# A change to a kernel

A Trainium2 kernel in Tile. Each change is traced through the code before it is run; then its result is given, and at the end why.

## The inputs

From the reference program:

~~~python
kernel_name = 'mk_cond_resid_d2_seqx_r2_08221c'
_drawn_inputs = setup_inputs
def setup_inputs(seed: int=0):
    np.random.seed(seed)
    _w = jnp.asarray
    def _rec_inputs():
        import jax
        import jax.numpy as jnp
        _rk = jax.random.key(seed)
        x = -0.0003929 + 0.9999 * jax.random.normal(jax.random.fold_in(_rk, 1), (4, 1024, 1024), jnp.float32)
        _lenS = 1024 - jax.random.randint(jax.random.fold_in(_rk, 7), (4,), 0, max(1, 1024 // 4) + 1, jnp.int32)
        _lenS2 = 1024 - jax.random.randint(jax.random.fold_in(_rk, 8), (4,), 0, max(1, 1024 // 4) + 1, jnp.int32)
        cond_2048 = 0.00782532 + 1.00527 * jax.random.normal(jax.random.fold_in(_rk, 11), (4, 1024), jnp.float32)
        return (x, cond_2048)
    x, cond_2048 = _rec_inputs()
    def _L0_cond_setup():
        import jax, jax.numpy as jnp
        import numpy as np
        HEADS = 16
        EPS = 1e-06
        def _rms_norm(x, g):
            xf = x.astype(jnp.float32)
            y = xf * jax.lax.rsqrt(jnp.mean(xf * xf, axis=-1, keepdims=True) + EPS)
            return y.astype(x.dtype) * g
        key = jax.random.key(seed)
        ks = jax.random.split(key, 6)
        b, n, dim, emb_dim = (4, 1024, 1024, 1024)
        d_head = dim // HEADS
        return {'x': jax.random.normal(ks[0], (b, n, dim), jnp.float32), 'emb': jax.random.normal(ks[1], (b, 1, emb_dim), jnp.float32), 'W_emb': jax.random.normal(ks[2], (emb_dim, 2 * dim), jnp.float32) * emb_dim ** (-0.5), 'b_emb': jnp.zeros((2 * dim,), jnp.float32), 'g_norm': jnp.ones((dim,), jnp.float32), 'W_qkv': jax.random.normal(ks[3], (dim, 3 * dim), jnp.float32) * dim ** (-0.5), 'g_q': jnp.ones((d_head,), jnp.float32), 'g_k': jnp.ones((d_head,), jnp.float32), 'W_out': jax.random.normal(ks[4], (dim, dim), jnp.float32) * dim ** (-0.5)}
    _L0_cond_all = _L0_cond_setup()
    _L0_cond_in = {k: v for k, v in _L0_cond_all.items() if k in ('W_emb', 'b_emb', 'g_norm', 'W_qkv', 'g_q', 'g_k', 'W_out')}
    del _L0_cond_all
    def _L1_cond_setup():
        import jax, jax.numpy as jnp
        import numpy as np
        key = jax.random.key(seed)
        k1, k2, k3 = jax.random.split(key, 3)
        B, L, D, K = (4, 2048, 1024, 4)
        x = jax.random.normal(k1, (B, L, D), dtype=jnp.float32)
        w = jax.random.normal(k2, (K, 1, D), dtype=jnp.float32) * 0.1
        b = jax.random.normal(k3, (D,), dtype=jnp.float32) * 0.1
        return {'x': x, 'w': w, 'b': b}
    _L1_cond_all = _L1_cond_setup()
    _L1_cond_in = {k: v for k, v in _L1_cond_all.items() if k in ('b',)}
    del _L1_cond_all
    return {'x': x, 'cond_2048': cond_2048, 'L0_cond_W_emb': _L0_cond_in['W_emb'], 'L0_cond_b_emb': _L0_cond_in['b_emb'], 'L0_cond_g_norm': _L0_cond_in['g_norm'], 'L0_cond_W_qkv': _L0_cond_in['W_qkv'], 'L0_cond_g_q': _L0_cond_in['g_q'], 'L0_cond_g_k': _L0_cond_in['g_k'], 'L0_cond_W_out': _L0_cond_in['W_out'], 'L1_cond_b': _L1_cond_in['b']}
def setup_inputs(seed=0):
    import zlib
    import numpy as np
    out = dict(_drawn_inputs(seed))
    spreads = {'L0_cond_b_emb': (0.0, 0.1),
     'L0_cond_g_norm': (1.0, 0.578),
     'L0_cond_g_q': (1.0, 0.6),
     'L0_cond_g_k': (1.0, 0.6)}
    factors = {}
    for name, (base, spread) in spreads.items():
        noise = np.random.default_rng([zlib.crc32(name.encode()), seed]).standard_normal(out[name].shape)
        drawn = base * np.exp(spread * noise) if base else spread * noise
        out[name] = jnp.asarray(drawn.astype(out[name].dtype))
    for name, factor in factors.items():
        out[name] = (out[name] * factor).astype(out[name].dtype)
    return out
~~~

## The kernel

This version passes the check below. Lines that stand in the diff are not repeated here, as marked.

~~~python
import math
from contextlib import ExitStack
import concourse.bass as bass
import concourse.tile as tile
from concourse import mybir
from concourse.masks import make_identity
from concourse._compat import with_exitstack
F32 = mybir.dt.float32
AF = mybir.ActivationFunctionType
ALU = mybir.AluOpType
AX = mybir.AxisListType
P = 128
HEADS = 16
EPS = 1e-06
@with_exitstack
def kernel_body(
    ctx: ExitStack,
    tc: tile.TileContext,
    x: bass.AP,
    cond: bass.AP,
    w_emb: bass.AP,
    b_emb: bass.AP,
    g_norm: bass.AP,
    w_qkv: bass.AP,
    g_q: bass.AP,
    g_k: bass.AP,
    w_out: bass.AP,
    conv_b: bass.AP,
    out: bass.AP,
):
    nc = tc.nc
    B, N, DIM = x.shape
    D = DIM // HEADS
    NJ = DIM // P
    NT = N // P
    HN = N // 2
# ... lines 37 to 52 stand in the diff
        turn[0] ^= 1
        if turn[0]:
            nc.scalar.copy(dst, src)
        else:
# ... lines 57 to 66 stand in the diff
    rows = const.tile([NR, P], F32, name="rows")
    nc.sync.dma_start(rows[R_COND:R_G, :], cond.rearrange("k (j p) -> (k j) p", p=P))
    nc.sync.dma_start(rows[R_G:R_CB, :], g_norm.rearrange("(j p) -> j p", p=P))
    nc.sync.dma_start(rows[R_CB:R_BE, :], conv_b.rearrange("(j p) -> j p", p=P))
    nc.sync.dma_start(rows[R_BE:R_GQ, :], b_emb.rearrange("(j p) -> j p", p=P))
    for i, g in enumerate((g_q, g_k)):
        for h in range(2):
            nc.sync.dma_start(rows[R_GQ + i : R_GQ + i + 1, h * D : (h + 1) * D], g.rearrange("(o d) -> o d", o=1))
    cols_ps = ps_t.tile([P, 512], F32, tag="t", name="cols_ps")
    nc.tensor.transpose(cols_ps[:, :NR], rows, ident[:NR, :NR])
    cols = const.tile([P, NR], F32, name="cols")
    nc.vector.tensor_copy(cols, cols_ps[:, :NR])
# ... lines 79 to 91 stand in the diff
                mod_ps[:, c, :], we[:, k, :], condT[:, k, :], start=(k == 0), stop=(k == NJ - 1)
            )
    mod = const.tile([P, 2 * NJ, B], F32, name="mod")
    nc.vector.tensor_add(
        mod, mod_ps, cols[:, R_BE:R_GQ].unsqueeze(2).to_broadcast([P, 2 * NJ, B])
    )
    gain = const.tile([P, NJ, B], F32, name="gain")
    nc.vector.scalar_tensor_tensor(
        gain,
        mod[:, :NJ, :],
        1.0,
        cols[:, R_G:R_CB].unsqueeze(2).to_broadcast([P, NJ, B]),
        ALU.add,
        ALU.mult,
    )
# ... lines 107 to 416 stand in the diff
    "L0_cond_W_emb",
    "L0_cond_b_emb",
    "L0_cond_g_norm",
    "L0_cond_W_qkv",
    "L0_cond_g_q",
    "L0_cond_g_k",
    "L0_cond_W_out",
    "L1_cond_b",
]
_OUTS = [((4, 1024, 1024), "float32")]
def kernel(**inputs):
    import numpy as _np
    import concourse.bacc as _bacc
    import concourse.tile as _tile
    from concourse import mybir as _mybir
    from concourse.bass_utils import run_bass_kernel_spmd as _run
    nc = _bacc.Bacc("TRN2", target_bir_lowering=False, num_devices=1)
    arrays, args = {}, []
    for name in _INS:
        a = _np.ascontiguousarray(inputs[name])
        arrays[f"in_{name}_dram"] = a
        args.append(nc.dram_tensor(f"in_{name}_dram", a.shape, _mybir.dt.from_np(a.dtype), kind="ExternalInput").ap())
    for i, (shape, dtype) in enumerate(_OUTS):
        dt = _mybir.dt.from_np(_np.dtype(dtype))
        args.append(nc.dram_tensor(f"out_{i}_dram", shape, dt, kind="ExternalOutput").ap())
    with _tile.TileContext(nc) as tc:
        kernel_body(tc, *args)
    r = _run(nc, [arrays], core_ids=[0])
    return r.results[0]["out_0_dram"]
~~~

## The check

Each version is built for the chip and then run in the instruction-level simulator with its race detector on. The run must end, and the outputs must be finite and agree with the reference within bounds. A version can fail by a data race, a semaphore race, a deadlock, NaN or inf, wrong values, a read of memory that it has not written, or a refusal by the build. The simulator fills memory that was never written with NaN and refuses most reads of bytes that still belong to an earlier tile. Tile gives a tile its slot at its first write; tiles of one tag take their slots in the order in which the code first writes them, while other ready work may be reordered; a deadlock over slots is found when the kernel is built.

## Change 1, to the kernel above

~~~diff
--- before.py
+++ after.py
@@ -37,16 +37,17 @@
     HT = NT // 2
     TAPS = cond.shape[0]
     PAD = TAPS - 1
-    QG = 2
-    NQG = NT // QG
+    W3 = 3 * P
+    KH = NJ // 2
     assert 2 * D == P and HN == 512 and B == TAPS
     const = ctx.enter_context(tc.tile_pool(name="const", bufs=1))
     wpool = ctx.enter_context(tc.tile_pool(name="wpool", bufs=1))
     apool = ctx.enter_context(tc.tile_pool(name="apool", bufs=1))
-    small = ctx.enter_context(tc.tile_pool(name="small", bufs=4))
+    small = ctx.enter_context(tc.tile_pool(name="small", bufs=2))
     ps_s = ctx.enter_context(tc.tile_pool(name="ps_s", bufs=2, space=bass.MemoryType.PSUM))
-    ps_t = ctx.enter_context(tc.tile_pool(name="ps_t", bufs=2, space=bass.MemoryType.PSUM))
     ps_m = ctx.enter_context(tc.tile_pool(name="ps_m", bufs=2, space=bass.MemoryType.PSUM))
+    ps_a = ctx.enter_context(tc.tile_pool(name="ps_a", bufs=1, space=bass.MemoryType.PSUM))
+    ps_t = ctx.enter_context(tc.tile_pool(name="ps_t", bufs=1, space=bass.MemoryType.PSUM))
     ctx.enter_context(tc.manual_schedule(engines={mybir.EngineType.PE}))
     turn = [0]
     def evacuate(dst, src):
@@ -57,10 +58,8 @@
             nc.vector.tensor_copy(dst, src)
     ident = const.tile([P, P], F32, name="ident")
     make_identity(nc, ident)
-    headmean = const.tile([P, 2], F32, name="headmean")
-    nc.vector.memset(headmean, 0.0)
-    nc.vector.memset(headmean[0:D, 0:1], 1.0 / D)
-    nc.vector.memset(headmean[D:P, 1:2], 1.0 / D)
+    ones = const.tile([P, D], F32, name="ones")
+    nc.vector.memset(ones, 1.0)
     R_COND, R_G, R_CB, R_BE = 0, TAPS * NJ, (TAPS + 1) * NJ, (TAPS + 2) * NJ
     R_GQ = R_BE + 2 * NJ
     NR = R_GQ + 2
@@ -79,13 +78,21 @@
     condT = const.tile([P, NJ, B], F32, name="condT")
     nc.vector.tensor_copy(condT, cols[:, R_COND:R_G].rearrange("p (b j) -> p j b", j=NJ))
     gqk = const.tile([P, 1], F32, name="gqk")
-    nc.vector.tensor_mul(gqk, cols[:, R_GQ : R_GQ + 1], cols[:, R_GQ + 1 : R_GQ + 2])
+    nc.vector.scalar_tensor_tensor(
+        gqk,
+        cols[:, R_GQ : R_GQ + 1],
+        1.0 / math.sqrt(D),
+        cols[:, R_GQ + 1 : R_GQ + 2],
+        ALU.mult,
+        ALU.mult,
+    )
     tap_self = const.tile([P, NJ], F32, name="tap_self")
     nc.vector.tensor_scalar_add(tap_self, cols[:, R_COND + PAD * NJ : R_G], 1.0)
+    halo = const.tile([P, NJ, PAD], F32, name="halo")
     mod_ps = ps_m.tile([P, 512], F32, tag="m", name="mod_ps")
     mod_ps = mod_ps[:, : 2 * NJ * B].rearrange("p (c b) -> p c b", b=B)
     for c in range(2 * NJ):
-        we = wpool.tile([P, NJ, P], F32, tag="w", name=f"we_{c}", bufs=4)
+        we = apool.tile([P, NJ, P], F32, tag="sp", name=f"we_{c}", bufs=10)
         nc.sync.dma_start(we, w_emb[:, c * P : (c + 1) * P].rearrange("(k p) d -> p k d", p=P))
         for k in range(NJ):
             nc.tensor.matmul(
@@ -107,310 +114,347 @@
     def rsqrt_(t):
         nc.scalar.activation(t, t, AF.Sqrt)
         nc.vector.reciprocal(t, t)
-    def norm_units(b, half, xnT):
-        xts = []
-        rn = small.tile([P, HT], F32, tag="rn", name=f"rn_{b}_{half}", bufs=2)
-        def load():
-            ss = small.tile([P, HT, 2], F32, tag="ss", name=f"ss_{b}_{half}", bufs=2)
-            for i in range(HT):
-                t0 = (half * HT + i) * P
-                xt = apool.tile([P, DIM], F32, tag="x", name=f"xt_{b}_{half}_{i}", bufs=5)
-                nc.sync.dma_start(xt, x[b, t0 : t0 + P, :])
+    class Quarter:
+        def __init__(self, b, q, xnT):
+            self.b, self.q, self.xnT = b, q, xnT
+        def load(self):
+            b, q = self.b, self.q
+            ss = small.tile([P, 2, 2], F32, tag="ss", name=f"ss_{b}_{q}")
+            rn = small.tile([P, 2], F32, tag="rn", name=f"rn_{b}_{q}")
+            self.xt = {}
+            for i in range(2):
+                t0 = (2 * q + i) * P
                 for g in range(2):
-                    sq = apool.tile([P, HN], F32, tag="sq", name=f"xsq_{b}_{half}_{i}_{g}", bufs=2)
-                    nc.scalar.activation(
-                        sq, xt[:, g * HN : (g + 1) * HN], AF.Square, accum_out=ss[:, i, g : g + 1]
-                    )
-                xts.append(xt)
+                    xt = apool.tile([P, HN], F32, tag="x", name=f"xt_{b}_{q}_{i}_{g}", bufs=9)
+                    nc.sync.dma_start(xt, x[b, t0 : t0 + P, g * HN : (g + 1) * HN])
+                    sq = apool.tile([P, HN], F32, tag="x", name=f"xsq_{b}_{q}_{i}_{g}", bufs=9)
+                    nc.scalar.activation(sq, xt, AF.Square, accum_out=ss[:, i, g : g + 1])
+                    self.xt[i, g] = xt
             nc.vector.tensor_add(rn, ss[:, :, 0], ss[:, :, 1])
             nc.vector.tensor_scalar(rn, rn, 1.0 / DIM, EPS, ALU.mult, ALU.add)
             rsqrt_(rn)
-            for i in range(HT):
-                nc.vector.tensor_scalar_mul(xts[i], xts[i], rn[:, i : i + 1])
-        def chunks(js):
-            for j in js:
-                tp = ps_t.tile([P, 512], F32, tag="t", name=f"xtp_{b}_{half}_{j}")
+            for i in range(2):
+                for g in range(2):
+                    nc.vector.tensor_scalar_mul(self.xt[i, g], self.xt[i, g], rn[:, i : i + 1])
+        def chunks(self, g):
+            b, q = self.b, self.q
+            tp = ps_s.tile([P, 4, 2 * P], F32, tag="s", name=f"xtp_{b}_{q}_{g}")
+            for jj in range(4):
+                for i in range(2):
+                    nc.tensor.transpose(
+                        tp[:, jj, i * P : (i + 1) * P], self.xt[i, g][:, jj * P : (jj + 1) * P], ident
+                    )
+            for jj in range(4):
+                j = 4 * g + jj
+                dst = self.xnT[:, j, q * 2 * P : (q + 1) * 2 * P]
+                s, t = gain[:, j, b : b + 1], mod[:, NJ + j, b : b + 1]
+                if jj // 2:
+                    nc.scalar.activation(dst, tp[:, jj, :], AF.Identity, bias=t, scale=s)
+                else:
+                    nc.vector.tensor_scalar(dst, tp[:, jj, :], s, t, ALU.mult, ALU.add)
+    class Pair:
+        def __init__(self, b, c):
+            self.b, self.c = b, c
+            self.qk = {}
+        def load(self):
+            b, c = self.b, self.c
+            self.w = []
+            for kh in range(2):
+                w = wpool.tile([P, KH, W3], F32, tag="w", name=f"w_{b}_{c}_{kh}", bufs=3)
+                for s in range(3):
+                    col = s * DIM + c * P
+                    nc.sync.dma_start(
+                        w[:, :, s * P : (s + 1) * P],
+                        w_qkv[kh * HN : (kh + 1) * HN, col : col + P].rearrange("(k p) d -> p k d", p=P),
+                    )
+                self.w.append(w)
+        def begin(self):
+            b, c = self.b, self.c
+            self.v = apool.tile([P, NT, P], F32, tag="v", name=f"v_{b}_{c}", bufs=3)
+            self.qT = apool.tile([P, N], F32, tag="qT", name=f"qT_{b}_{c}", bufs=2)
+            self.kT = apool.tile([P, N], F32, tag="kT", name=f"kT_{b}_{c}", bufs=2)
+        def project(self, t):
+            b, c = self.b, self.c
+            pm = ps_m.tile([P, 512], F32, tag="m", name=f"pqkv_{b}_{c}_{t}")
+            for k in range(NJ):
+                nc.tensor.matmul(
+                    pm[:, :W3],
+                    xn[b][:, k, t * P : (t + 1) * P],
+                    self.w[k // KH][:, k % KH, :],
+                    start=(k == 0),
+                    stop=(k == NJ - 1),
+                )
+            g = t // HT
+            if t % HT == 0:
+                self.qk[g] = apool.tile([P, HT, 2 * P], F32, tag="qk", name=f"qk_{b}_{c}_{g}", bufs=2)
+            nc.scalar.copy(self.qk[g][:, t % HT, :], pm[:, : 2 * P])
+            nc.vector.tensor_copy(self.v[:, t, :], pm[:, 2 * P : W3])
+            if t % HT == HT - 1:
+                self.normalize(g)
+        def normalize(self, g):
+            b, c = self.b, self.c
+            qk = self.qk[g].rearrange("p t (h d) -> p (t h) d", d=D)
+            ms = small.tile([P, 4 * HT], F32, tag="ms", name=f"ms_{b}_{c}_{g}")
+            for i in range(2):
+                sq = apool.tile([P, 2 * HT, D], F32, tag="x", name=f"sq_{b}_{c}_{g}_{i}", bufs=9)
+                part = qk[:, 2 * HT * i : 2 * HT * (i + 1), :]
+                nc.gpsimd.tensor_tensor(sq, part, part, ALU.mult)
+                nc.vector.tensor_reduce(ms[:, 2 * HT * i : 2 * HT * (i + 1)], sq, AX.X, ALU.add)
+            nc.vector.tensor_scalar(ms, ms, 1.0 / D, EPS, ALU.mult, ALU.add)
+            rsqrt_(ms)
+            nc.vector.tensor_mul(qk, qk, ms.unsqueeze(2).to_broadcast([P, 4 * HT, D]))
+        def transposes(self, g):
+            b, c = self.b, self.c
+            cols_ = slice(g * HN, (g + 1) * HN)
+            for s, dst in ((1, self.kT), (0, self.qT)):
+                tp = ps_t.tile([P, 512], F32, tag="t", name=f"qkt_{b}_{c}_{g}_{s}")
                 for i in range(HT):
                     nc.tensor.transpose(
-                        tp[:, i * P : (i + 1) * P], xts[i][:, j * P : (j + 1) * P], ident
+                        tp[:, i * P : (i + 1) * P], self.qk[g][:, i, s * P : (s + 1) * P], ident
                     )
-                dst = xnT[:, j, half * HN : (half + 1) * HN]
-                s, t = gain[:, j, b : b + 1], mod[:, NJ + j, b : b + 1]
-                if j % 2:
-                    nc.scalar.activation(dst, tp, AF.Identity, bias=t, scale=s)
+                if s:
+                    nc.vector.tensor_scalar_mul(dst[:, cols_], tp, gqk)
                 else:
-                    nc.vector.tensor_scalar(dst, tp, s, t, ALU.mult, ALU.add)
-        return [load, lambda: chunks(range(NJ // 2)), lambda: chunks(range(NJ // 2, NJ))]
-    class Pair:
-        pass
-    def qk_units(b, c, xnT, pr):
-        pr.ms = small.tile([P, 2, NT, 2], F32, tag="ms", name=f"ms_{b}_{c}", bufs=2)
-        pr.qscale = small.tile([P, NT, 2], F32, tag="qscale", name=f"qscale_{b}_{c}", bufs=2)
-        pr.t = [
-            apool.tile([P, N], F32, tag=tag, name=f"{tag}_{b}_{c}", bufs=2) for tag in ("qT", "kT")
-        ]
-        ws = []
-        def load():
-            for s in range(2):
-                w = wpool.tile([P, NJ, P], F32, tag="w", name=f"w_{b}_{c}_{s}", bufs=4)
-                col = s * DIM + c * P
-                nc.sync.dma_start(w, w_qkv[:, col : col + P].rearrange("(k p) d -> p k d", p=P))
-                ws.append(w)
-        def project(s, half):
-            cols_ = slice(half * HN, (half + 1) * HN)
-            pm = ps_m.tile([P, 512], F32, tag="m", name=f"pqk_{b}_{c}_{s}_{half}")
-            for k in range(NJ):
+                    nc.scalar.copy(dst[:, cols_], tp)
+    class Unit:
+        def __init__(self, pr, half):
+            self.pr, self.half = pr, half
+            self.name = f"{pr.b}_{pr.c}_{half}"
+            self.sp = []
+        def scores(self, kts):
+            pr = self.pr
+            for kt in kts:
+                ps = ps_s.tile([P, 2, HN], F32, tag="s", name=f"s_{self.name}_{kt}")
+                for h in range(2):
+                    nc.tensor.matmul(
+                        ps[:, h, :],
+                        pr.kT[h * D : (h + 1) * D, kt * P : (kt + 1) * P],
+                        pr.qT[h * D : (h + 1) * D, self.half * HN : (self.half + 1) * HN],
+                        start=True,
+                        stop=True,
+                    )
+                sp = apool.tile([P, 2, HN], F32, tag="sp", name=f"sp_{self.name}_{kt}", bufs=10)
+                nc.scalar.copy(sp, ps)
+                self.sp.append(sp)
+                if kt == 1:
+                    self.mx = apool.tile([P, 2, HN], F32, tag="mx", name=f"mx_{self.name}", bufs=1)
+                if kt:
+                    nc.vector.tensor_max(self.mx, self.mx if kt > 1 else self.sp[0], sp)
+        def maximum(self):
+            tp = ps_s.tile([P, 2 * HT, P], F32, tag="s", name=f"mxt_{self.name}")
+            mx = self.mx.rearrange("p h (t q) -> p (h t) q", q=P)
+            for i in range(2 * HT):
+                nc.tensor.transpose(tp[:, i, :], mx[:, i, :], ident)
+            self.m = small.tile([P, 2 * HT], F32, tag="m", name=f"m_{self.name}")
+            nc.vector.tensor_reduce(self.m, tp, AX.X, ALU.max)
+        def softmax(self):
+            mb = ps_s.tile([P, 2 * HT, P], F32, tag="s", name=f"mb_{self.name}")
+            for i in range(2 * HT):
+                nc.tensor.transpose(mb[:, i, :], self.m[:, i : i + 1].to_broadcast([P, P]), ident)
+            mb = mb.rearrange("p (h t) q -> p h (t q)", h=2)
+            self.sum = apool.tile([P, 2, HN], F32, tag="sum", name=f"sum_{self.name}", bufs=1)
+            for kt in range(NT):
+                sp = self.sp[kt]
+                nc.vector.tensor_sub(sp, sp, mb)
+                nc.scalar.activation(sp, sp, AF.Exp)
+                if kt:
+                    nc.gpsimd.tensor_tensor(self.sum, self.sum if kt > 1 else self.sp[0], sp, ALU.add)
+        def values(self, kts):
+            if kts[0] == 0:
+                self.pav = ps_a.tile([P, HN], F32, tag="a", name=f"pav_{self.name}")
+            for kt in kts:
+                for h in range(2):
+                    nc.tensor.matmul(
+                        self.pav[h * D : (h + 1) * D, :],
+                        self.pr.v[:, kt, h * D : (h + 1) * D],
+                        self.sp[kt][:, h, :],
+                        start=(kt == 0),
+                        stop=(kt == NT - 1),
+                    )
+        def finish(self):
+            b, c = self.pr.b, self.pr.c
+            tot = ps_t.tile([P, HN], F32, tag="t", name=f"tot_{self.name}")
+            for h in range(2):
                 nc.tensor.matmul(
-                    pm, ws[s][:, k, :], xnT[:, k, cols_], start=(k == 0), stop=(k == NJ - 1)
-                )
-            sq = apool.tile([P, HN], F32, tag="sq", name=f"sq_{b}_{c}_{s}_{half}", bufs=2)
-            nc.scalar.activation(sq, pm, AF.Square)
-            if s == 0:
-                nc.vector.tensor_copy(pr.t[0][:, cols_], pm)
-            else:
-                nc.vector.tensor_scalar_mul(pr.t[1][:, cols_], pm, gqk)
-            mt = ps_t.tile([P, 512], F32, tag="t", name=f"mt_{b}_{c}_{s}_{half}")
+                    tot[h * D : (h + 1) * D, :], ones, self.sum[:, h, :], start=True, stop=True
+                )
+            rec = apool.tile([P, HN], F32, tag="rec", name=f"rec_{self.name}", bufs=1)
+            nc.vector.reciprocal(rec, tot)
+            if self.half == 0:
+                oTs[b, c] = apool.tile([P, N], F32, tag="oT", name=f"oT_{b}_{c}", bufs=9)
+            nc.vector.tensor_mul(oTs[b, c][:, self.half * HN : (self.half + 1) * HN], self.pav, rec)
+    class Out:
+        def __init__(self, b, j, half):
+            self.b, self.j, self.half = b, j, half
+            self.name = f"{b}_{j}_{half}"
+        def load(self):
+            b, j, half = self.b, self.j, self.half
+            js = slice(j * P, (j + 1) * P)
+            self.w = []
+            for kh in range(2):
+                w = wpool.tile([P, KH, P], F32, tag="wo", name=f"wo_{self.name}_{kh}", bufs=3)
+                nc.sync.dma_start(w, w_out[kh * HN : (kh + 1) * HN, js].rearrange("(k p) d -> p k d", p=P))
+                self.w.append(w)
+            d = self.w[j // KH][:, j % KH, :]
+            nc.vector.tensor_add(d, d, ident)
+            self.xc = apool.tile([P, HT, P], F32, tag="x", name=f"xc_{self.name}", bufs=9)
+            nc.sync.dma_start(
+                self.xc, x[b, half * HN : (half + 1) * HN, js].rearrange("(t p) d -> p t d", p=P)
+            )
+        def product(self, kh):
+            b, j, half = self.b, self.j, self.half
+            if kh == 0:
+                self.pm = ps_m.tile([P, 512], F32, tag="m", name=f"po_{self.name}")
+            for k in range(kh * KH, (kh + 1) * KH):
+                nc.tensor.matmul(
+                    self.pm,
+                    self.w[kh][:, k % KH, :],
+                    oTs[b, k][:, half * HN : (half + 1) * HN],
+                    start=(k == 0),
+                    stop=False,
+                )
+            if kh == 0:
+                return
             for i in range(HT):
                 nc.tensor.matmul(
-                    mt[:, 2 * i : 2 * i + 2], sq[:, i * P : (i + 1) * P], headmean, start=True, stop=True
-                )
-            nc.vector.tensor_scalar_add(
-                pr.ms[:, s, half * HT : (half + 1) * HT, :].rearrange("p t h -> p (t h)"),
-                mt[:, : 2 * HT],
-                EPS,
-            )
-        def finish():
-            rsqrt_(pr.ms.rearrange("p s t h -> p (s t h)"))
-            nc.vector.tensor_scalar_mul(pr.qscale, pr.ms[:, 0], 1.0 / math.sqrt(D))
-            for half in range(2):
-                cols_ = slice(half * HN, (half + 1) * HN)
-                rb = apool.tile([P, HT, 2, D], F32, tag="rb", name=f"rbk_{b}_{c}_{half}", bufs=2)
-                nc.vector.tensor_copy(
-                    rb,
-                    pr.ms[:, 1, half * HT : (half + 1) * HT, :].unsqueeze(3).to_broadcast([P, HT, 2, D]),
-                )
-                tp = ps_t.tile([P, 512], F32, tag="t", name=f"rkt_{b}_{c}_{half}")
-                for i in range(HT):
-                    nc.tensor.transpose(
-                        tp[:, i * P : (i + 1) * P], rb[:, i].rearrange("p h d -> p (h d)"), ident
-                    )
-                nc.vector.tensor_mul(pr.t[1][:, cols_], pr.t[1][:, cols_], tp)
-        return load, [lambda s=s, h=h: project(s, h) for s in range(2) for h in range(2)], finish
-    def v_units(b, g, xnT, v):
-        ws = []
-        def load():
-            w = wpool.tile([P, NJ, 2 * P], F32, tag="wv", name=f"wv_{b}_{g}", bufs=1)
-            col = 2 * DIM + g * 2 * P
-            nc.sync.dma_start(w, w_qkv[:, col : col + 2 * P].rearrange("(k p) d -> p k d", p=P))
-            ws.append(w)
-        def project(u):
-            pm = ps_m.tile([P, 512], F32, tag="m", name=f"pv_{b}_{g}_{u}")
-            for i in range(2):
-                t0 = (2 * u + i) * P
-                for k in range(NJ):
-                    nc.tensor.matmul(
-                        pm[:, i * 2 * P : (i + 1) * 2 * P],
-                        xnT[:, k, t0 : t0 + P],
-                        ws[0][:, k, :],
-                        start=(k == 0),
-                        stop=(k == NJ - 1),
-                    )
-            evacuate(v[:, 2 * u : 2 * u + 2, :].rearrange("p t d -> p (t d)"), pm)
-        return load, [lambda u=u: project(u) for u in range(NT // 2)]
-    def softmax_tile(pr, st, b, c, qt):
-        sps = [
-            ps_s.tile([P, N], F32, tag="s", name=f"s_{b}_{c}_{qt}_{h}") for h in range(2)
-        ]
-        for half in range(2):
-            for h in range(2):
-                nc.tensor.matmul(
-                    sps[h][:, half * HN : (half + 1) * HN],
-                    pr.t[0][h * D : (h + 1) * D, qt * P : (qt + 1) * P],
-                    pr.t[1][h * D : (h + 1) * D, half * HN : (half + 1) * HN],
-                    start=True,
-                    stop=True,
-                )
-        for h in range(2):
-            sc = pr.qscale[:, qt, h : h + 1]
-            nm = small.tile([P, 1], F32, tag="nm", name=f"nm_{b}_{c}_{qt}_{h}")
-            nc.vector.tensor_reduce(nm, sps[h], AX.X, ALU.max, negate=True)
-            nc.vector.tensor_mul(nm, nm, sc)
-            pt = apool.tile([P, N], F32, tag="p", name=f"p_{b}_{c}_{qt}_{h}", bufs=8)
-            i = qt % QG
-            nc.scalar.activation(
-                pt, sps[h], AF.Exp, bias=nm, scale=sc, accum_out=st.rs[:, i, h : h + 1]
-            )
-            st.p[(i, h)] = pt
-    def attend_begin(st):
-        st.pav = ps_m.tile([P, 512], F32, tag="m", name=f"pav_{st.name}")
-    def transpose_keys(st, kts):
-        for kt in kts:
-            tp = ps_t.tile([P, 512], F32, tag="t", name=f"ptp_{st.name}_{kt}")
-            for h in range(2):
-                for i in range(QG):
-                    o = (h * QG + i) * P
-                    nc.tensor.transpose(
-                        tp[:, o : o + P], st.p[(i, h)][:, kt * P : (kt + 1) * P], ident
-                    )
-            pT = apool.tile([P, 2, QG * P], F32, tag="pT", name=f"pT_{st.name}_{kt}", bufs=7)
-            evacuate(pT.rearrange("p h q -> p (h q)"), tp)
-            st.pT[kt] = pT
-    def attend_keys(st, kts):
-        for kt in kts:
-            for h in range(2):
-                nc.tensor.matmul(
-                    st.pav[h * D : (h + 1) * D, : QG * P],
-                    st.v[:, kt, st.vcol + h * D : st.vcol + (h + 1) * D],
-                    st.pT[kt][:, h, :],
-                    start=(kt == 0),
-                    stop=(kt == NT - 1),
-                )
-    def attend_end(st):
-        nc.vector.reciprocal(st.rs, st.rs)
-        rb = small.tile([P, QG, 2, D], F32, tag="rbo", name=f"rbo_{st.name}", bufs=2)
-        nc.vector.tensor_copy(rb, st.rs.unsqueeze(3).to_broadcast([P, QG, 2, D]))
-        tp = ps_t.tile([P, 512], F32, tag="t", name=f"rot_{st.name}")
-        for i in range(QG):
-            nc.tensor.transpose(
-                tp[:, i * P : (i + 1) * P], rb[:, i].rearrange("p h d -> p (h d)"), ident
-            )
-        nc.scalar.copy(st.o, st.pav[:, : QG * P])
-        nc.vector.tensor_mul(st.o, st.o, tp[:, : QG * P])
-    def out_unit(b, j, oT):
-        js = slice(j * P, (j + 1) * P)
-        w = wpool.tile([P, NJ, P], F32, tag="w", name=f"wo_{b}_{j}", bufs=4)
-        nc.sync.dma_start(w, w_out[:, js].rearrange("(k p) d -> p k d", p=P))
-        nc.vector.tensor_add(w[:, j, :], w[:, j, :], ident)
-        xc = apool.tile([P, NT, P], F32, tag="x", name=f"xc_{b}_{j}", bufs=5)
-        nc.sync.dma_start(xc, x[b, :, js].rearrange("(t p) d -> p t d", p=P))
-        x1 = apool.tile([P, PAD + N], F32, tag="x1", name=f"x1_{b}_{j}", bufs=1)
-        nc.vector.memset(x1[:, :PAD], 0.0)
-        y = apool.tile([P, N], F32, tag="x", name=f"y_{b}_{j}", bufs=5)
-        for half in range(2):
-            pm = ps_m.tile([P, 512], F32, tag="m", name=f"po_{b}_{j}_{half}")
-            for k in range(NJ):
-                nc.tensor.matmul(
-                    pm, w[:, k, :], oT[k][:, half * HN : (half + 1) * HN], start=(k == 0), stop=False
-                )
-            for i in range(HT):
-                nc.tensor.matmul(
-                    pm[:, i * P : (i + 1) * P],
-                    xc[:, half * HT + i, :],
+                    self.pm[:, i * P : (i + 1) * P],
+                    self.xc[:, i, :],
                     ident,
                     start=False,
                     stop=(i == HT - 1),
                 )
-            nc.scalar.copy(x1[:, PAD + half * HN : PAD + (half + 1) * HN], pm)
+            x1 = apool.tile([P, PAD + HN], F32, tag="x1", name=f"x1_{self.name}", bufs=2)
+            if half:
+                nc.vector.tensor_copy(x1[:, :PAD], halo[:, j, :])
+            else:
+                nc.vector.memset(x1[:, :PAD], 0.0)
+            nc.scalar.copy(x1[:, PAD:], self.pm)
+            self.y = apool.tile([P, HN], F32, tag="x", name=f"y_{self.name}", bufs=9)
             nc.scalar.activation(
-                y[:, half * HN : (half + 1) * HN],
-                pm,
+                self.y,
+                self.pm,
                 AF.Identity,
                 bias=cols[:, R_CB + j : R_CB + j + 1],
                 scale=tap_self[:, j : j + 1],
             )
-        for k in range(PAD - 1, -1, -1):
-            r = R_COND + k * NJ + j
-            nc.vector.scalar_tensor_tensor(
-                y, x1[:, k : k + N], cols[:, r : r + 1], y, ALU.mult, ALU.add
+            for k in range(PAD - 1, -1, -1):
+                r = R_COND + k * NJ + j
+                nc.vector.scalar_tensor_tensor(
+                    self.y, x1[:, k : k + HN], cols[:, r : r + 1], self.y, ALU.mult, ALU.add
+                )
+            if half == 0:
+                nc.vector.tensor_copy(halo[:, j, :], x1[:, HN : HN + PAD])
+        def store(self):
+            b, j, half = self.b, self.j, self.half
+            tp = ps_t.tile([P, 512], F32, tag="t", name=f"otp_{self.name}")
+            for i in range(HT):
+                nc.tensor.transpose(
+                    tp[:, i * P : (i + 1) * P], self.y[:, i * P : (i + 1) * P], ident
+                )
+            ot = apool.tile([P, HT, P], F32, tag="x", name=f"ot_{self.name}", bufs=9)
+            evacuate(ot.rearrange("p t d -> p (t d)"), tp)
+            nc.gpsimd.dma_start(
+                out[b, half * HN : (half + 1) * HN, j * P : (j + 1) * P].rearrange("(t p) d -> p t d", p=P), ot
             )
-        ot = apool.tile([P, NT, P], F32, tag="x", name=f"ot_{b}_{j}", bufs=5)
+    SEGMENTS = 6
+    xn, oTs, pairs, quarters = {}, {}, {}, {}
+    def outs(b, half, js):
+        pieces, late = [], None
+        for j in js:
+            o = Out(b, j, half)
+            pieces.append((0.0, o.load))
+            pieces.append((3.5, lambda o=o: o.product(0)))
+            if late is not None:
+                pieces.append((0.4, late))
+            pieces.append((3.9, lambda o=o: o.product(1)))
+            late = o.store
+        pieces.append((0.4, late))
+        return pieces
+    def start_batch(b):
+        xn[b] = apool.tile([P, NJ, N], F32, tag="xnT", name=f"xnT_{b}", bufs=1)
+        for q in range(4):
+            quarters[b, q] = Quarter(b, q, xn[b])
+    order = [(b, c) for b in range(B) for c in range(NJ)]
+    def between(n, half):
+        b, c = order[n]
+        pieces = []
+        if half == 0:
+            pieces.append((0.9, lambda: pairs[b, c].transposes(1)))
+        nxt = order[n + 1] if n + 1 < len(order) else None
+        if nxt is not None:
+            if half == 0:
+                pr = pairs[nxt] = Pair(*nxt)
+                pieces.append((0.0, pr.load))
+                if nxt[1] == 0:
+                    start_batch(nxt[0])
+            pr = pairs[nxt]
+            if nxt[1] == 0:
+                for q in (2 * half, 2 * half + 1):
+                    pieces.append((0.0, quarters[nxt[0], q].load))
+                    for g in range(2):
+                        pieces.append((0.9, lambda q=q, g=g: quarters[nxt[0], q].chunks(g)))
+            if half == 0:
+                pieces.append((0.0, pr.begin))
+            else:
+                pieces.append((0.9, lambda: pr.transposes(0)))
+            pieces += [(5.2, lambda t=t: pr.project(t)) for t in range(half * HT, (half + 1) * HT)]
+        if b > 0 and 2 * c + half < 3:
+            js = [(0, 0, 5), (0, 5, 8, 1, 0, 2), (1, 2, 8)][2 * c + half]
+            for i in range(0, len(js), 3):
+                pieces += outs(b - 1, js[i], range(js[i + 1], js[i + 2]))
+        if nxt is None and half == 1:
+            pieces += outs(b, 0, range(NJ))
+        return pieces
+    def cut(pieces, empty):
+        total, parts = sum(t for t, _ in pieces), SEGMENTS - empty
+        stretches, done = [[] for _ in range(SEGMENTS)], 0.0
+        for t, piece in pieces:
+            part = min(parts - 1, int(parts * (done + t / 2) / max(total, 1e-9)))
+            stretches[empty + part].append(piece)
+            done += t
+        return stretches
+    start_batch(0)
+    first = pairs[order[0]] = Pair(*order[0])
+    first.load()
+    first.begin()
+    for q in range(4):
+        quarters[0, q].load()
+        for g in range(2):
+            quarters[0, q].chunks(g)
+        for t in (2 * q, 2 * q + 1):
+            first.project(t)
+    first.transposes(0)
+    last = None
+    for n in range(len(order)):
         for half in range(2):
-            tp = ps_t.tile([P, 512], F32, tag="t", name=f"otp_{b}_{j}_{half}")
-            for i in range(HT):
-                t0 = (half * HT + i) * P
-                nc.tensor.transpose(tp[:, i * P : (i + 1) * P], y[:, t0 : t0 + P], ident)
-            evacuate(ot[:, half * HT : (half + 1) * HT, :].rearrange("p t d -> p (t d)"), tp)
-        nc.gpsimd.dma_start(out[b, :, js].rearrange("(t p) d -> p t d", p=P), ot)
-    xn = {}
-    vs = {}
-    oTs = {}
-    pairs = {}
-    def pair_units(b, c):
-        units = []
-        if c == 0:
-            def begin(b=b):
-                xn[b] = apool.tile([P, NJ, N], F32, tag="xnT", name=f"xnT_{b}", bufs=1)
-            units.append(begin)
-            lazy = []
-            def norm(half, n, b=b):
-                if n == 0:
-                    lazy.append(norm_units(b, half, xn[b]))
-                lazy[half][n]()
-            units += [lambda h=h, n=n: norm(h, n) for h in range(2) for n in range(3)]
-        made = {}
-        def loads():
-            pr = pairs[b, c] = Pair()
-            made["qk"] = qk_units(b, c, xn[b], pr)
-            made["qk"][0]()
-            if c % 2 == 0:
-                v = vs[b, c // 2] = apool.tile(
-                    [P, NT, 2 * P], F32, tag="v", name=f"v_{b}_{c // 2}", bufs=2
-                )
-                made["v"] = v_units(b, c // 2, xn[b], v)
-                made["v"][0]()
-        units.append(loads)
-        units += [lambda i=i: made["qk"][1][i]() for i in range(4)]
-        units.append(lambda: made["qk"][2]())
-        if c % 2 == 0:
-            units += [lambda i=i: made["v"][1][i]() for i in range(NT // 2)]
-        return units
-    class Step:
-        pass
-    order = [(b, c) for b in range(B) for c in range(NJ)]
-    for unit in pair_units(*order[0]):
-        unit()
-    ready = []
-    todo = []
-    def product():
-        if not ready:
-            return
-        st, kts = ready.pop(0)
-        if kts[0] == 0:
-            attend_begin(st)
-        attend_keys(st, kts)
-        if kts[-1] == NT - 1:
-            attend_end(st)
-    def transposes():
-        if todo:
-            st, kts = todo.pop(0)
-            transpose_keys(st, kts)
-            ready.append((st, kts))
-    def keys(st):
-        return [(st, range(i * NT // QG, (i + 1) * NT // QG)) for i in range(QG)]
-    last = None
-    for n, (b, c) in enumerate(order):
-        between = []
-        if n + 1 < len(order):
-            between += pair_units(*order[n + 1])
-        if c == 0 and b > 0:
-            between += [lambda j=j, b=b: out_unit(b - 1, j, oTs[b - 1]) for j in range(NJ)]
-        if c == 0:
-            oTs[b] = []
-        oTs[b].append(apool.tile([P, N], F32, tag="oT", name=f"oT_{b}_{c}", bufs=9))
-        for qg in range(NQG):
-            st = Step()
-            st.name = f"{b}_{c}_{qg}"
-            st.p = {}
-            st.pT = {}
-            st.v, st.vcol = vs[b, c // 2], (c % 2) * P
-            st.o = oTs[b][c][:, qg * QG * P : (qg + 1) * QG * P]
-            st.rs = small.tile([P, QG, 2], F32, tag="rs", name=f"rs_{st.name}")
+            unit = Unit(pairs[order[n]], half)
+            ends = n == len(order) - 1 and half == 1
+            stretches = iter(cut(between(n, half), 2 if ends else 0))
+            def fill():
+                for piece in next(stretches):
+                    piece()
+            unit.scores((0, 1))
             if last is not None:
-                todo += keys(last)
-            last = st
-            for i in range(QG):
-                softmax_tile(pairs[b, c], st, b, c, qg * QG + i)
-                product()
-                slot, slots = qg * QG + i, NQG * QG
-                for unit in between[slot * len(between) // slots : (slot + 1) * len(between) // slots]:
-                    unit()
-                transposes()
-    todo += keys(last)
-    while todo or ready:
-        transposes()
-        product()
-    for j in range(NJ):
-        out_unit(B - 1, j, oTs[B - 1])
+                last.values(range(0, HT))
+            fill()
+            unit.scores((2, 3))
+            fill()
+            unit.scores((4, 5))
+            if last is not None:
+                last.values(range(HT, NT))
+                last.finish()
+            fill()
+            unit.scores((6, 7))
+            fill()
+            unit.maximum()
+            fill()
+            unit.softmax()
+            fill()
+            last = unit
+    last.values(range(NT))
+    last.finish()
+    for _, piece in outs(B - 1, 1, range(NJ)):
+        piece()
 _INS = [
     "x",
     "cond_2048",
~~~

### Trace

1. Hunks in order.
- Pools: `small` bufs 4 to 2; PSUM becomes `ps_s` 2, `ps_m` 2, `ps_a` 1, `ps_t` 1; `W3` = 384, `KH` = 4.
- `headmean` removed, `ones` [128, 64] added.
- `gqk` now carries 1/sqrt(D); `halo` [128, 8, 3] added; `we_c` moves to tag `sp`, bufs 10.
- The body is replaced by classes `Quarter`, `Pair`, `Unit` and `Out`, with tags `x`, `w`, `wo`, `v`, `qT`, `kT`, `qk`, `sp`, `mx`, `sum`, `rec`, `oT`, `x1`, `xnT`.
- The driver changes: `between` lists work pieces, and `cut` spreads them over six stretches between the parts of a unit.

2. PSUM space. An `s` tile is [128, 4, 256] or [128, 2, 512] or [128, 8, 128] fp32, 4096 bytes, two banks; two buffers take 4. `m` takes 2, `a` 1, `t` 1. The total is 8, which is exactly what the Trainium skill's PSUM page gives. Each matmul writes at most 512 fp32 columns: `ps[:, h, :]` is one bank. This fits.

3. SBUF space, bytes per partition.
- wpool: 3 × 6144 + 3 × 2048 = 24576.
- apool: `sp` 40960, `x` 9 × 2048 = 18432, `v` 12288, `qT` 8192, `kT` 8192, `qk` 8192, `mx` 4096, `sum` 4096, `rec` 2048, `oT` 36864, `x1` 2 × 2080 = 4160, `xnT` 32768; together 180288.
- const: 512 + 256 + 512 + 288 + 128 + 32 + 32 + 96 + 256 + 128 = 2240.
- small: `ss` 64, `rn` 64, `ms` 128, `m` 64 = 320.
- The sum is 207424. The Trainium skill's SBUF page puts about 208 KiB, 212992 bytes, as usable. About 5.4 KiB is left.

4. Does tag `sp` run out? One unit holds 8 tiles until the next unit's `last.values`. `scores((0, 1))` brings it to 10; `values(range(0, HT))` frees 4; `scores((2, 3))` gives 8 and `scores((4, 5))` gives 10; `values(range(HT, NT))` frees the last 4 before `scores((6, 7))`. Ten buffers suffice in code order, which is also the order PE is held to by `manual_schedule`.

5. Other slot counts in code order.
- `v`: at (n+1, half 0), pairs n, n+1 and n+2 are live, three of three.
- `qT` and `kT`: pair n+1 is first written by `transposes(0)` in unit (n, 1), so n and n+1 are live, two of two.
- `x`: a quarter holds four `xt` plus one transient `sq`; an output block holds `xc`, one `y` and one `ot`. Nine suffice.
- `mx`, `sum`, `rec`, `pav`: each is read out before the next unit writes its own. For example `last.finish()` reads `sum` and `pav` before `unit.softmax()` writes the next `sum`.
No slot cycle shows in these counts.

6. Operand legality. GpSimd runs `tensor_tensor(sq, part, part, ...)` and the `sum` additions, all in SBUF. `tensor_sub(sp, sp, mb)` and `tensor_mul(oTs..., self.pav, rec)` each have one PSUM input. `pav` and `tot` place the two heads on partitions 0..63 and 64..127, separate quadrants, so the `start=True` of one clears no bits of the other by the PSUM page's zero region. These close.

7. Who writes `kT` before `scores` reads it? `transposes(0)` writes columns 0..511 and `transposes(1)` columns 512..1023, through `cols_ = slice(g * HN, (g + 1) * HN)`. `scores` reads `kT[..., kt * P : (kt + 1) * P]`. So kt 0..3 needs only g = 0, while kt = 4 reads columns 512..639 and needs g = 1. In unit (n, 0) that g = 1 work is not fixed in place: it is the piece `(0.9, lambda: pairs[b, c].transposes(1))`, placed by `cut`. The question is which stretch it lands in. Stretch 0 runs after `scores((0, 1))`, stretch 1 after `scores((2, 3))`, stretch 2 after `scores((4, 5))`, stretch 3 after `scores((6, 7))`. It must be 0 or 1.

8. First trip, n = 0, half 0: pieces are `transposes(1)` 0.9, load 0.0, begin 0.0 and four projections of 5.2. The total is 21.7, and the part is int(6 × 0.45 / 21.7) = int(0.124) = 0. Columns 512..1023 are written before kt = 4. Correct.

9. Middle trips. At n = 8 (b = 1, c = 0) output pieces make the total larger, so the part is still 0. At n = 7 the quarter pieces also enlarge it, and the part is 0. Every n up to 30 has the four projections, hence a total of at least 21.7.

10. Last trip, n = 31 (b = 3, c = 7), half 0. `nxt = order[n + 1] if n + 1 < len(order) else None` gives None, so no load, begin or projection is added. `if b > 0 and 2 * c + half < 3` is 14 < 3, false. `if nxt is None and half == 1` is false for half 0. The list is the single 0.9 piece.
`ends` needs half 1, so `empty` = 0 and `parts` = 6. `total` = 0.9, `done + t / 2` = 0.45, and 6 × 0.45 / 0.9 = 3. Rounding could at most bring it just under 3, giving 2. Either way `transposes(1)` lands in stretch 2 or 3, both after `unit.scores((4, 5))`.

11. Could another line have written those columns? The tile `kT_3_7` is made in `begin` during unit (30, 0). In unit (30, 1) `transposes(0)` writes only columns 0..511. `project(7)` calls `normalize(1)`, which writes `qk`, not `kT`. In unit (31, 0) nothing precedes `scores((4, 5))` but scores, `last.values` and empty stretches. So the matmul at kt = 4, with `pr.kT[h * D : (h + 1) * D, 512:640]`, reads columns of this tile with no earlier write. The slot is one of two and previously served pair 29, so those bytes are an earlier tile's.

12. Can scheduling save it? The read precedes the write in code, so the dependency tracked is write after read, keeping the late write behind the read. PE is also in manual order, and the transposes feeding the write come after the score matmuls there. The fault holds on every schedule.

13. Remaining places. `qT` columns 512..1023 are needed only in half 1, after stretch 3, so they close. `halo[:, j, :]` is written in half 0 and read in half 1 of the same batch; the `js` table gives half 0 for j 0..7 before half 1 for each j, and the last batch does likewise. `outs(b, 0, ...)` in unit (31, 1) begins at stretch 2 because `empty` = 2, after `last.finish()` has written half 0 of `oTs[3, 7]`; this closes and shows what the same care would have needed in half 0.

14. Weighing: space, slots and operand rules close. One fault is certain: in the last pair's first unit the only piece is centred by `cut`, so the key transposes follow the scores that use them. The forecast is a refused read of unwritten columns of `kT_3_7` still holding an earlier tile's data.

Verdict before the run: it reads memory that it has not written, or goes out of bounds (chance of passing: 4 in 100).

### Result

The version read memory that it had not written, or went out of bounds.

~~~text
RuntimeError: Attempt to read data for sbuf tensor kT_3_7_14356 (id: 1643) accessed memory that's potentially conflicting with
  - kT_3_5_13600 (line 175, id: 1567)
~~~

## Trying a fix

Steps 10 and 11 found it: the tile refused, `kT_3_7`, is that of unit (31, 0), whose lone `transposes(1)` piece lands after `scores((4, 5))`. `kT_3_5` is pair 29, the slot's earlier user. `cut` needs a floor under `total`.

~~~diff
--- before.py
+++ after.py
@@ -410,5 +410,5 @@
         stretches, done = [[] for _ in range(SEGMENTS)], 0.0
         for t, piece in pieces:
-            part = min(parts - 1, int(parts * (done + t / 2) / max(total, 1e-9)))
+            part = min(parts - 1, int(parts * (done + t / 2) / max(total, HT * 5.2)))
             stretches[empty + part].append(piece)
             done += t
~~~

The floor is 20.8, so the lone piece gets int(6 × 0.45 / 20.8) = 0 and both key and query columns are written after `scores((0, 1))`. Every other list totals at least 21.7, including the output list of (31, 1), so no other placement moves. No tile or space is added, and the order matches earlier units. The remaining risk is a fault in the closing output work or wrong values that the refused read hid. Chance of passing: 88 in 100.

The patched version passed the check.

The run confirms that with the floor of `HT * 5.2` the read closes, and that nothing behind it fails the check; the patched version was not run on a chip. The patch cures the fault by moving the late write ahead of its first read, and gives up nothing: only the placement for unit (31, 0) changes. It does tie `cut` to the projection weight 5.2, so the deadline still rests on weights rather than on a fixed call.

## Why change 1 failed

The rule is in the code: a score matmul may read only key columns already written, so the piece that writes columns 512 to 1023 of `kT` must land in stretch 0 or 1. Up to `order[30]`, the four 5.2 projections listed after it kept it in stretch 0. The kernel before the change called `finish` of the next pair's units before that pair's first `softmax_tile`, so no such deadline existed inside a pair.

A run on a chip would be harmed too: by the code, the scores of the last pair's first half would use stale keys of another pair. Not run.

The trace in hindsight. Step 10 decided it, by running `cut` for `order[31]` rather than stopping at the first and middle trips; step 11 excluded any other writer and named the slot's earlier user as pair 29. Recounted, and holding: 207424 bytes in step 3, 10 live `sp` tiles in step 4, 21.7 and int(0.124) = 0 in step 8, stretch 2 or 3 in step 10.

The failing result names only the two tensors, not the reading instruction. The pass of the patched version, which moves that one piece and nothing else, settles that the late placement was the fault, and that the space and slots of steps 2 to 6 build and run in the simulator. No step rested on left-out lines.

To carry over. When work is spread over slots by relative weight, run the distribution for the last iteration, where most pieces vanish, and check that each piece still precedes the first read of what it writes.
